# Cross-attention over image and text context, then a top-k routed decoder layer

A Trainium2 kernel in raw Bass, and a series of changes to it. Each change is traced through the code, then its result is given.

The kernel first walks 32 batches through `over_batches`, a software pipeline that normalises `x`, attends to image and text keys, adds the residual and scores each token. It ranks the scores, gathers the 448 selected tokens by indirect DMA as four chunks of 112 rows, and runs one decoder layer on them: rotary attention with 16 query and 8 key/value heads, then a gated MLP whose result is mixed with the token by a sigmoid gate and scattered to the output. Many matmul operands are split into a rounded part made by the scalar engine and a remainder made by GpSimd or the vector engine, and `mm3` sums three products in PSUM. The eight PSUM banks are one tensor, `ps`, reused by each stage. Each engine has its own queue, and semaphores such as `val_full`, `val_ready` and `gate_step` order work between them.

## The inputs

The reference program's inputs, by name, type and shape:

~~~text
x: float32 [32, 112, 512]
ctx_2048: float32 [32, 375, 512]
L0_xattn_q_w: float32 [512, 512]
L0_xattn_q_b: float32 [512]
L0_xattn_k_w: float32 [512, 512]
L0_xattn_k_b: float32 [512]
L0_xattn_v_w: float32 [512, 512]
L0_xattn_v_b: float32 [512]
L0_xattn_k_img_w: float32 [512, 512]
L0_xattn_k_img_b: float32 [512]
L0_xattn_v_img_w: float32 [512, 512]
L0_xattn_v_img_b: float32 [512]
L0_xattn_o_w: float32 [512, 512]
L0_xattn_o_b: float32 [512]
L0_xattn_norm_q_w: float32 [512]
L0_xattn_norm_k_w: float32 [512]
L0_xattn_norm_k_img_w: float32 [512]
L0_ffn_w_router: float32 [512]
L0_ffn_wq: float32 [512, 2048]
L0_ffn_bq: float32 [2048]
L0_ffn_wk: float32 [512, 1024]
L0_ffn_bk: float32 [1024]
L0_ffn_wv: float32 [512, 1024]
L0_ffn_bv: float32 [1024]
L0_ffn_wo: float32 [2048, 512]
L0_ffn_w_gate: float32 [512, 2048]
L0_ffn_w_up: float32 [512, 2048]
L0_ffn_w_down: float32 [2048, 512]
L0_ffn_ln1_w: float32 [512]
L0_ffn_ln2_w: float32 [512]
~~~

## The kernel

This version passes the check below. Parts that the changes do not touch are left out, as marked.

~~~python
from contextlib import ExitStack
import concourse.bass as bass
from concourse import mybir
ACT = mybir.ActivationFunctionType
ALU = mybir.AluOpType
AX = mybir.AxisListType
F32 = mybir.dt.float32
F32R = mybir.dt.float32r
BF16 = mybir.dt.bfloat16
B, L, D = 32, 112, 512
IMG, CTX = 257, 375
TXT = CTX - IMG
NH, HD = 16, 32
P = 128
KC = D // P
GH = P // HD
NG = NH // GH
IMG_MAIN = IMG - 1
TAIL = TXT
NKEY = CTX + 1
CHUNK_C = TXT + 1
CTXC = TXT + IMG_MAIN
TOK_ROWS = (L, TXT, P, P)
KEY_AT = (None, 0, TAIL + 1, TAIL + 1 + P)
LN_EPS, RMS_EPS = 1e-5, 1e-6
SCALE = HD ** -0.5
CTX_PARTS = (slice(0, TXT), slice(TXT, CTXC))
CHUNKS = [(0, CHUNK_C), (CHUNK_C, P), (CHUNK_C + P, P)]
TOPK = max(1, int(L * 0.125))
S = B * TOPK
NC = S // L
BPC = B // NC
FH, FKV, FD = 16, 8, 128
FF = 2048
FC = FF // P
FSCALE = FD ** -0.5
HALF = FD // 2
LAG = 3
MASKED = -1e30
FAR = 1000.0
def build(nc, t, out):
    with ExitStack() as ctx:
        def sb(name, shape, dt=F32):
            return ctx.enter_context(nc.sbuf_tensor(name, shape, dt))
        def sem(name):
            return ctx.enter_context(nc.semaphore(name))
        ps = ctx.enter_context(nc.psum_tensor("ps", [P, 8, 512], F32))
        bank0, bank1 = ps[:, 0, :], ps[:, 1, :]
        vtail_dram = nc.dram_tensor("vtail_dram", (B, D), F32, kind="Internal").ap()
        xh_dram = nc.dram_tensor("xh_dram", (B * L, 2 * D), F32, kind="Internal").ap()
        score_dram = nc.dram_tensor("score_dram", (B, L), F32, kind="Internal").ap()
# ... lines 52 to 62 left out
        def p1(name, shape, dt=F32):
            return phase1.enter_context(nc.sbuf_tensor(name, shape, dt))
        W = ["k", "q", "k_img", "v_img", "v", "o"]
# ... lines 66 to 137 left out
        ring = [raw_weights.enter_context(nc.sbuf_tensor(f"ring{j}", [P, 4 * FF], F32)) for j in range(3)]
        raw_weights.close()
        ring_lo = [sb(f"ring_lo{j}", [P, 4 * FF], F32R) for j in range(3)]
        def parts(rings):
            whole = [r[:].rearrange("p (c n) -> p c n", c=KC) for r in rings]
            half = [rings[1][:, 2 * FF * e:2 * FF * (e + 1)].rearrange("p (c n) -> p c n", c=KC) for e in range(2)]
            return whole[0], half[0], half[1], whole[0], whole[1], rings[2][:].rearrange("p (c n) -> p c n", c=FC)
# ... lines 145 to 159 left out
        over_hT = under_hT.enter_context(nc.sbuf_tensor("over_hT", [P, KC, S], F32))
# ... lines 161 to 163 left out
        hT_lo = over_normed.enter_context(nc.sbuf_tensor("hT_lo", [P, KC, S], F32R))
# ... lines 165 to 169 left out
        def tk(name, shape, dt=F32):
            return topk.enter_context(nc.sbuf_tensor(name, shape, dt))
# ... lines 172 to 178 left out
        qT = qk.enter_context(nc.sbuf_tensor("qT", [P, FH, S], F32))
        kT = qk.enter_context(nc.sbuf_tensor("kT", [P, FKV, S], F32))
# ... lines 181 to 183 left out
        m_prod = mlp.enter_context(nc.sbuf_tensor("m_prod", [P, 2, S], F32))
        m_hi = mlp.enter_context(nc.sbuf_tensor("m_hi", [P, 2, S], F32R))
        m_lo = mlp.enter_context(nc.sbuf_tensor("m_lo", [P, 2, S], F32R))
        down_hi = mlp.enter_context(nc.sbuf_tensor("down_hi", [P, 3, D], F32R))
        mlp.enter_context(nc.sbuf_tensor("mlp_gap", [P, FH * S - 6 * S - 3 * D], F32))
        gate_up_hi = mlp.enter_context(nc.sbuf_tensor("gate_up_hi", [P, 3, 2, KC, P], F32R))
# ... lines 190 to 192 left out
        head_hi = over_vals.enter_context(nc.sbuf_tensor("head_hi", [P, 4, KC, FD], F32R))
# ... lines 194 to 255 left out
        def slot1(n, k):
            return 4 * n - 1 + k if not isinstance(n, int) or n else k
        def o_slot(i):
            return 4 * i + 6 if not isinstance(i, int) or i < B - 1 else 4 * B - 1
        def proj_slot(n, k):
            return (b0_full, b0_done, bank0, 4 * n + k // 2) if k % 2 == 0 else (b1_full, b1_done, bank1, slot1(n, k // 2))
        def over_batches(eng, pre, body):
            pre()
            body(0, 1, 2, None)
            body(1, 2, 3, 0)
            with eng.Fori(2, B - 2) as i:
                body(i, i + 1, i + 2, i - 1)
            body(B - 2, B - 1, None, B - 3)
            body(B - 1, None, None, B - 2)
        PIECES = 2 * len(W)
        def head_weights(h):
            if h < FH + FKV:
                w, lo, cols = (wq, wq_lo, slice(h * FD, (h + 1) * FD)) if h < FH else (wk, wk_lo, slice((h - FH) * FD, (h - FH + 1) * FD))
                return w[:, :, cols], lo[:, :, cols], head_hi[:, h % 4]
            cols = slice(512 * (h - FH - FKV), 512 * (h - FH - FKV + 1))
            return wv[:, :, cols], wv_lo[:, :, cols], wv_hi[:, :, cols]
        @block.sync
        def _(sp):
            def load_x(m):
                sp.dma_start(x_in[:], t["x"][bass.ds(m, 1)].rearrange("o t d -> t (o d)")).then_inc(x_loaded, 16)
            def load_ctx(n):
                sp.dma_start(ctx_raw[:], t["ctx"][bass.ds(n, 1)].rearrange("o p c n -> p (o c) n")).then_inc(ctx_loaded, 16)
            def load_piece(j):
                sp.dma_start(stage[:, j % 2, :], t["w_" + W[j // 2]].rearrange(
                    "(c p) o -> p c o", p=P)[:, 2 * (j % 2):2 * (j % 2) + 2, :]).then_inc(piece_loaded[j % 2], 16)
            def load_tail(n):
                sp.dma_start(v_last[TXT:TXT + 1, :], vtail_dram[bass.ds(n, 1)]).then_inc(vtail_loaded, 16)
# ... lines 288 to 303 left out
                def load_rows(names, loaded):
                    for dst, name in names:
                        sp.dma_start(dst, t[name].partition_broadcast(dst.shape[0])).then_inc(loaded, 16)
# ... lines 307 to 366 left out
        def _(pool):
            def split_ctx(n):
                for part, cols in enumerate(CTX_PARTS):
                    pool.wait_ge(ctx_hi_done, 2 * n + part + 1)
                    nc.gpsimd.tensor_tensor(ctx_lo[:, :, cols], ctx_raw[:, :, cols], ctx_hi[:, :, cols].bitcast(F32), ALU.subtract).then_inc(ctx_lo_done, 1)
            def normalise_x(m):
                pool.wait_ge(ln1_step, 2 * m + 2)
                nc.gpsimd.tensor_tensor(ln1_var[:], ln1_mv[:, 1:2], ln_eps[0:L], ALU.add).then_inc(ln1_fixed, 1)
                pool.wait_ge(ln1_fixed, 3 * m + 1)
                nc.gpsimd.tensor_tensor(ln1_rstd[:], ln1_var[:], neg_half[0:L], ALU.pow).then_inc(ln1_fixed, 1)
                pool.wait_ge(ln1_fixed, 3 * m + 2)
                pool.sem_inc(passed, 1)
                nc.gpsimd.tensor_scalar(ln1_shift[:], ln1_mv[:, 0:1], ln1_rstd[:], -1.0, ALU.mult, ALU.mult).then_inc(ln1_fixed, 1)
                pool.wait_ge(ln1_fixed, 3 * m + 3)
                pool.sem_inc(passed, 1)
                nc.gpsimd.tensor_scalar(xn[:], x_in[:], ln1_rstd[:], ln1_shift[:], ALU.mult, ALU.add).then_inc(xn_ready, 1)
            def normalise_h(p):
                pool.wait_ge(ln2_step, 2 * p + 2)
                nc.gpsimd.tensor_tensor(ln2_var[:], ln2_mv[:, 1:2], ln_eps[0:L], ALU.add).then_inc(ln2_fixed, 1)
                pool.wait_ge(ln2_fixed, 3 * p + 1)
                nc.gpsimd.tensor_tensor(ln2_rstd[:], ln2_var[:], neg_half[0:L], ALU.pow).then_inc(ln2_fixed, 1)
                pool.wait_ge(ln2_fixed, 3 * p + 2)
                pool.sem_inc(passed, 1)
                nc.gpsimd.tensor_scalar(ln2_shift[:], ln2_mv[:, 0:1], ln2_rstd[:], -1.0, ALU.mult, ALU.mult).then_inc(ln2_fixed, 1)
                pool.wait_ge(ln2_fixed, 3 * p + 3)
                pool.sem_inc(passed, 1)
                nc.gpsimd.tensor_scalar(xh[:, 1], xh[:, 0], ln2_rstd[:], ln2_shift[:], ALU.mult, ALU.add).then_inc(h_ready, 1)
            def inverse_rms(n, k):
                pool.wait_ge(sq_done, 4 * n + k + 1)
                nc.gpsimd.tensor_tensor(rstd1[:, k:k + 1], sq_sum[:, k:k + 1], neg_half[:], ALU.pow).then_inc(rms_inv, 1)
            def output(p):
                pool.wait_ge(score_ready, p + 1)
                nc.gpsimd.tensor_tensor(out_sb[:], xh[:, 0], xh[:, 1], ALU.add).then_inc(out_ready, 1)
            def residual(i):
                pool.wait_ge(xres_loaded, 16 * i + 16)
                nc.gpsimd.tensor_tensor(xh[:, 0], xh[:, 0], out_bias[:], ALU.add).then_inc(xres_ready, 1)
            def pre():
                nc.gpsimd.memset(ident[:], 0.0)
# ... lines 405 to 432 left out
                pool.wait_ge(tail_step, 1)
                nc.gpsimd.tensor_tensor(rstd1[0:B, 4:5], sq_sum[0:B, 4:5], rms_eps[0:B], ALU.add).then_inc(tail_step, 1)
                pool.wait_ge(tail_step, 2)
                nc.gpsimd.tensor_tensor(sq_sum[0:B, 4:5], rstd1[0:B, 4:5], neg_half[0:B], ALU.pow).then_inc(tail_step, 1)
# ... lines 437 to 452 left out
                if p is None:
                    pool.wait_ge(rows_ready, 2)
                residual(i)
                if n is not None:
                    inverse_rms(n, 3)
            over_batches(pool, pre, body)
            normalise_h(B - 1)
            output(B - 1)
            def weights_lo(h):
                pool.wait_ge(w_hi_done, h + 1)
                w, lo, hi = head_weights(h)
                nc.gpsimd.tensor_tensor(lo, w, hi.bitcast(F32), ALU.subtract).then_inc(w_lo_done, 1)
            for h in range(4):
                weights_lo(h)
            pool.wait_ge(tok_ready, 1)
            for c in range(NC):
                nc.gpsimd.indirect_dma_start(xh_sel[:, c].rearrange("l a d -> l (a d)"), None, xh_dram,
                                             bass.IndirectOffsetOnAxis(ap=tok[:, c:c + 1], axis=0)).then_inc(gathered[c], 16)
            pool.wait_ge(rope_ready, 4)
            nc.gpsimd.memset(causal[:], 0.0)
            nc.gpsimd.memset(ident_bf[:], 0.0).then_inc(consts2, 1)
            pool.wait_ge(consts2, 1)
            nc.gpsimd.affine_select(out=causal[:], in_=causal[:], compare_op=ALU.is_ge, fill=MASKED, base=0,
                                    pattern=[[-1, L]], channel_multiplier=1)
            nc.gpsimd.affine_select(out=ident_bf[:], in_=ident_bf[:], compare_op=ALU.not_equal, fill=1.0, base=0,
                                    pattern=[[-1, L]], channel_multiplier=1).then_inc(consts2, 1)
            def rotate(h):
                pool.wait_ge(head_read, h + 1)
                dst = qT[:, h, :] if h < FH else kT[:, h - FH, :]
                nc.gpsimd.tensor_tensor(dst, dst, rows4[:, h % 4], ALU.add).then_inc(head_ready, 1)
            for h in range(FH + FKV):
                if h + 4 < FH + FKV + 2:
                    weights_lo(h + 4)
                rotate(h)
            def gate_up_rest(j):
                pool.wait_ge(gate_up_hi_done, j + 1)
                for e, (w, lo) in enumerate(((w_gate, w_gate_lo), (w_up, w_up_lo))):
                    cols = slice(j * P, (j + 1) * P)
                    last = nc.gpsimd.tensor_tensor(lo[:, :, cols], w[:, :, cols], gate_up_hi[:, j % 3, e].bitcast(F32), ALU.subtract)
                last.then_inc(gate_up_lo_done, 1)
# ... lines 493 to 499 left out
            for c in range(NC):
                pool.wait_ge(final_ready, c + 1)
                nc.gpsimd.indirect_dma_start(out.rearrange("b l d -> (b l) d"), bass.IndirectOffsetOnAxis(ap=tok[:, c:c + 1], axis=0),
                                             keep[:, c], None).then_inc(scattered, 16)
            pool.wait_ge(scattered, 16 * NC)
        @block.scalar
        def _(act):
            def split_ctx(n, part):
                cols = CTX_PARTS[part]
                if part == 0:
                    act.wait_ge(ctx_loaded, 16 * n + 16)
                nc.scalar.activation(ctx_hi[:, :, cols], ctx_raw[:, :, cols], ACT.Copy).then_inc(ctx_hi_done, 1)
            def x_hi(n):
                act.wait_ge(xT_full, n + 1)
                nc.scalar.activation(xT_hi[:], ps[:, 6, 0:KC * L].rearrange("p (c l) -> p c l", c=KC), ACT.Copy).then_inc(xT_hi_done, 1)
            def squares(n, k):
                rows = TOK_ROWS[k]
                _, done, _, slot = proj_slot(n, k)
                act.wait_ge(done, slot + 1)
                if not isinstance(n, int) or n or k:
                    act.wait_ge(sq_done, 4 * n + k)
                nc.scalar.activation(sq_junk[0:rows], proj[0:rows, k, :], ACT.Square, scale=D ** -0.5,
                                     accum_out=sq_sum[0:rows, k:k + 1]).then_inc(sq_done, 1)
            def scale_q(n):
                act.wait_ge(rms_inv, 4 * n + 1)
                nc.scalar.activation(proj[0:L, 0, 0:D], proj[0:L, 0, 0:D], ACT.Copy, scale=rstd1[0:L, 0:1]).then_inc(q_scaled, 1)
            def split_kq(n):
                act.wait_ge(turned, 4 * n + 1)
# ... lines 528 to 538 left out
            def turn_top(i, e):
                act.wait_ge(top_full, 2 * i + e + 1)
                nc.scalar.activation(topT[e][:], ps[:, 7, e * L:(e + 1) * L], ACT.Copy).then_inc(topT_ready, 1)
            def exps(i, g):
                act.wait_ge(st_full, 4 * i + g + 1)
                if g >= 2:
                    act.wait_ge(pv_full, 4 * i + g - 1)
                nc.scalar.activation(prob[0:CHUNK_C, g % 2, 0, :].rearrange("p (j q) -> p j q", j=GH),
                                     ps[0:CHUNK_C, 2:6, 0:L], ACT.Exp).then_inc(exp_done, 1)
                nc.scalar.activation(prob[:, g % 2, 1:3, :].rearrange("p c (j q) -> p j c q", j=GH),
                                     ps[:, 2:6, L:3 * L].rearrange("p j (c q) -> p j c q", c=2), ACT.Exp).then_inc(exp_done, 1)
            def value_image(n, k):
                full, done, slot, bank, dst = ((b0_full, b0_done, 4 * n + 2, bank0, v_a), (b1_full, b1_done, slot1(n, 2), bank1, v_b))[k]
                act.wait_ge(full, slot + 1)
                if not isinstance(n, int) or n:
                    act.wait_ge(pv_full, 4 * n)
                nc.scalar.activation(dst[:], bank, ACT.Copy).then_inc(done, 1)
            def value_text(i):
                act.wait_ge(b0_full, 4 * i + 4)
                nc.scalar.activation(v_txt[0:TXT], bank0[0:TXT], ACT.Copy).then_inc(b0_done, 1)
            def o_hi(i):
                act.wait_ge(pv_done, 4 * i + 4)
                nc.scalar.activation(oT_hi[:], oT, ACT.Copy).then_inc(oT_hi_done, 1)
            def pre():
# ... lines 563 to 565 left out
                def piece(j):
                    act.wait_ge(piece_loaded[j % 2], 16 * (j // 2) + 16)
                    nc.scalar.activation(w_hi[W[j // 2]][:, 2 * (j % 2):2 * (j % 2) + 2, :],
                                         stage[:, j % 2, :].rearrange("p (c o) -> p c o", c=2), ACT.Copy).then_inc(piece_hi, 1)
# ... lines 570 to 586 left out
                act.wait_ge(sq_done, 4)
                nc.scalar.activation(sq_junk[0:B, 0:D], tail_proj, ACT.Square, scale=D ** -0.5, accum_out=sq_sum[0:B, 4:5]).then_inc(tail_step, 1)
                for j in range(10, PIECES):
                    piece(j)
# ... lines 591 to 628 left out
            def token_roots(k):
                act.wait_ge(sums_ready, k + 1)
                nc.scalar.activation(rstd[:], sums[:], ACT.Sqrt, bias=rms_eps[0:L], scale=1.0 / D).then_inc(root_ready, 1)
            def hT_scaled(k, at):
                act.wait_ge(fvec_loaded, 32)
                for kc in range(KC):
                    act.wait_ge(hT_full, KC * k + kc + 1)
                    nc.scalar.activation(hT_hi[:, kc, :], ps[:, 4 + kc, 0:S], ACT.Copy, scale=fvec[:, at + kc:at + kc + 1]).then_inc(hT_hi_done, 1)
            def weights_hi(h):
                act.wait_ge(ring_loaded[0 if h < FH else 1], 16 if h < FH else 32)
                if 4 <= h < FH + FKV:
                    act.wait_ge(head_full, h - 3)
                if h >= FH + FKV:
                    act.wait_ge(head_full, FH)
                w, _, hi = head_weights(h)
                nc.scalar.activation(hi, w, ACT.Copy).then_inc(w_hi_done, 1)
            for h in range(4):
                weights_hi(h)
            act.wait_ge(rope_full, 2)
            for k, table in enumerate((cos, sin)):
                nc.scalar.activation(table[:], ps[:, 2 + k, 0:S], ACT.Copy).then_inc(rope_ready, 1)
            for k, table in enumerate((cos_k, sin_k)):
                nc.scalar.activation(table[:], ps[:, 2 + k, 0:S], ACT.Copy, scale=FSCALE).then_inc(rope_ready, 1)
            token_roots(0)
            hT_scaled(0, FH + FKV)
# ... lines 654 to 664 left out
            for k in range(FH * NC + LAG):
                if k < FH * NC:
                    c = k % NC
                    n_keys = (c + 1) * L
                    act.wait_ge(top_ready, k + 1)
                    if k > LAG:
                        act.wait_ge(pT_full, k - LAG)
                    nc.scalar.activation(prob2[:, k % (LAG + 1), 0:n_keys], ps[0:L, c, 0:n_keys], ACT.Exp, bias=neg_top[:, c:c + 1],
                                         accum_out=prob_sum[:, c:c + 1]).then_inc(prob_ready, 1)
                if k >= LAG:
                    turn_evac(k - LAG)
            def gate_up_rounded(j):
                if j >= 3:
                    act.wait_ge(mlp_full, j - 2)
                for e, w in enumerate((w_gate, w_up)):
                    last = nc.scalar.activation(gate_up_hi[:, j % 3, e], w[:, :, j * P:(j + 1) * P], ACT.Copy)
                last.then_inc(gate_up_hi_done, 1)
            def hidden_rounded(j):
                act.wait_ge(hid_ready, j + 1)
                if j >= 2:
                    act.wait_ge(down_step, j - 1)
                nc.scalar.activation(m_hi[:, j % 2, :], m_prod[:, j % 2, :], ACT.Copy).then_inc(m_hi_done, 1)
            act.wait_ge(gate_step, NC)
            nc.scalar.activation(gate_e[:], sel_score[:], ACT.Exp, scale=-1.0).then_inc(gate_exp, 1)
            act.wait_ge(attn_full, FH)
            act.wait_ge(ring_loaded[0], 32)
            act.wait_ge(ring_loaded[1], 48)
            gate_up_rounded(0)
            gate_up_rounded(1)
            token_roots(1)
            hT_scaled(1, FH + FKV + KC)
            for j in range(FC):
                if j + 2 < FC:
                    gate_up_rounded(j + 2)
                act.wait_ge(mlp_full, j + 1)
                if j >= 2:
                    act.wait_ge(hid_ready, j - 1)
                nc.scalar.activation(silu_e[:, j % 2, :], ps[:, 2 * (j % 2), 0:S], ACT.Exp, scale=-1.0).then_inc(silu_exp, 1)
                if j:
                    hidden_rounded(j - 1)
                if j == 0:
                    act.wait_ge(ring_loaded[2], 32)
# ... lines 707 to 711 left out
        def _(dve):
            def ln1(m):
                dve.wait_ge(x_loaded, 16 * m + 16)
                nc.vector.bn_stats(ln1_stats[:], x_in[:]).then_inc(ln1_step, 1)
                dve.wait_ge(ln1_step, 2 * m + 1)
                dve.sem_inc(passed, 1)
                nc.vector.bn_aggr(ln1_mv[:], ln1_stats[:]).then_inc(ln1_step, 1)
            def x_rest(n):
                dve.wait_ge(xT_hi_done, n + 1)
                nc.vector.tensor_tensor(xT_lo[:], ps[:, 6, 0:KC * L].rearrange("p (c l) -> p c l", c=KC),
                                        xT_hi[:].bitcast(F32), ALU.subtract).then_inc(xT_lo_done, 1)
            def add_bias(n, k):
                rows, bias = TOK_ROWS[k], (q_bias, k_bias, ki_bias, ki_bias)[k]
                full, done, bank, slot = proj_slot(n, k)
                dve.wait_ge(full, slot + 1)
                nc.vector.tensor_tensor(proj[0:rows, k, 0:D], bank[0:rows], bias[0:rows], ALU.add).then_inc(done, 1)
            def scale_k(n, k):
                rows = TOK_ROWS[k]
                dve.wait_ge(rms_inv, 4 * n + k + 1)
                nc.vector.scalar_tensor_tensor(proj[0:rows, k, 0:D], proj[0:rows, k, 0:D], rstd1[0:rows, k:k + 1],
                                               (w_txt if k == 1 else w_img)[0:rows], ALU.mult, ALU.mult).then_inc(scaled, 1)
            def tail_keys(n):
                dve.wait_ge(turned, 4 * n + 1)
                nc.vector.tensor_copy(k_hi[:, :, TAIL:TAIL + 1], k_tail_hi[:, :, bass.ds(n, 1)])
                nc.vector.tensor_copy(k_all[:, :, TAIL:TAIL + 1], k_tail[:, :, bass.ds(n, 1)]).then_inc(k_tail_done, 1)
            def group_max(i, g):
                dve.wait_ge(s_full, 4 * i + g + 1)
                if g % 2 == 0:
                    dve.wait_ge(top_full, 2 * i - 1 + g // 2 if not isinstance(i, int) or i else 0)
                rows = top[g // 2][:].rearrange("l (j r) -> l j r", j=GH)
                nc.vector.tensor_reduce(rows[:, :, 2 * g], ps[0:L, 2:6, 0:TXT], AX.X, ALU.max)
                nc.vector.tensor_reduce(rows[:, :, 2 * g + 1], ps[0:L, 2:6, TAIL:CTX], AX.X, ALU.max).then_inc(s_done, 1)
            def normalise(i, g):
                dve.wait_ge(pv_full, 4 * i + g + 1)
                bank = ps[:, 6 + g % 2, 0:4 * L].rearrange("p (k q) -> p k q", k=4)
                nc.vector.reciprocal(rec[:], bank[:, 2:4]).then_inc(norm_step, 1)
                dve.wait_ge(norm_step, 8 * i + 2 * g + 1)
                nc.vector.tensor_tensor(o_two[:], bank[:, 0:2], rec[:], ALU.mult).then_inc(norm_step, 1)
                dve.wait_ge(norm_step, 8 * i + 2 * g + 2)
                if g == 0 and (not isinstance(i, int) or i):
                    dve.wait_ge(oT_lo_done, i)
                nc.vector.tensor_tensor(oT[:, g], o_two[:, 0], o_two[:, 1], ALU.add).then_inc(pv_done, 1)
            def o_rest(i):
                dve.wait_ge(oT_hi_done, i + 1)
                nc.vector.tensor_tensor(oT_lo[:], oT, oT_hi[:].bitcast(F32), ALU.subtract).then_inc(oT_lo_done, 1)
            def add_residual(p):
                dve.wait_ge(b1_full, o_slot(p) + 1)
                dve.wait_ge(xres_ready, p + 1)
                nc.vector.tensor_tensor(xh[:, 0], bank1[0:L], xh[:, 0], ALU.add).then_inc(b1_done, 1)
            def ln2(p):
                dve.wait_ge(b1_done, o_slot(p) + 1)
                nc.vector.bn_stats(ln2_stats[:], xh[:, 0]).then_inc(ln2_step, 1)
                dve.wait_ge(ln2_step, 2 * p + 1)
                dve.sem_inc(passed, 1)
                nc.vector.bn_aggr(ln2_mv[:], ln2_stats[:]).then_inc(ln2_step, 1)
            def ranks(q):
                dve.wait_ge(score_row_loaded, 16 * q + 16)
                nc.vector.scalar_tensor_tensor(equal, score_row[:], score_now[:], later[:], ALU.is_equal, ALU.mult).then_inc(rank_step, 1)
                dve.wait_ge(rank_step, q + 1)
                nc.vector.scalar_tensor_tensor(equal, score_row[:], score_now[:], equal, ALU.is_ge, ALU.subtract,
                                               accum_out=rank[:, bass.ds(q, 1)]).then_inc(rank_done, 1)
            def score(p):
                dve.wait_ge(h_ready, p + 1)
                dve.wait_ge(out_stored, 16 * p + 16)
                nc.vector.scalar_tensor_tensor(score_junk[:], xh[:, 1], 1.0, wr[:], ALU.mult, ALU.mult,
                                               accum_out=score_now[:]).then_inc(score_ready, 1)
            def pre():
                ln1(0)
# ... lines 780 to 784 left out
                def piece(j):
                    dve.wait_ge(piece_hi, j + 1)
                    c2 = slice(2 * (j % 2), 2 * (j % 2) + 2)
                    nc.vector.tensor_tensor(w_lo[W[j // 2]][:, c2, :], stage[:, j % 2, :].rearrange("p (c o) -> p c o", c=2),
                                            w_hi[W[j // 2]][:, c2, :].bitcast(F32), ALU.subtract).then_inc(piece_lo, 1)
# ... lines 790 to 831 left out
                dve.wait_ge(out_rows_loaded, 16 * 2)
                nc.vector.tensor_tensor(out_bias[:], ps[0:L, 7, :], out_bias[:], ALU.add).then_inc(rows_ready, 1)
            def body(i, n, m, p):
                group_max(i, 0)
# ... lines 836 to 880 left out
            dve.wait_ge(before_full, 1)
            nc.vector.scalar_tensor_tensor(before[:], chosen[:], -FAR, ps[0:L, 0, 0:B], ALU.mult, ALU.add).then_inc(rank_step, 1)
            dve.wait_ge(rank_step, B + 1)
            nc.vector.tensor_tensor(slot_hot[:], before[:].unsqueeze(2).to_broadcast([L, B, TOPK]),
                                    slot_far[:].unsqueeze(1).to_broadcast([L, B, TOPK]), ALU.is_equal).then_inc(hot_ready, 1)
            dve.wait_ge(tok_full, 1)
            nc.vector.tensor_tensor(tok[:], ps[0:L, 1, 0:NC], token_base[:], ALU.add).then_inc(tok_ready, 1)
            def normalise_tokens(k, src):
                dve.wait_ge(root_ready, k + 1)
                nc.vector.reciprocal(rstd[:], rstd[:]).then_inc(rstd_ready, 1)
                dve.wait_ge(rstd_ready, k + 1)
                for c in range(NC):
                    nc.vector.tensor_scalar(normed[:, c], src(c), rstd[:, c:c + 1], None, ALU.mult).then_inc(normed_ready, 1)
            for c in range(NC):
                dve.wait_ge(gathered[c], 16)
# ... lines 896 to 900 left out
            def hT_rest(k, at):
                dve.wait_ge(hT_full, KC * k + KC)
                dve.wait_ge(fvec_loaded, 32)
                for kc in range(KC):
                    dve.wait_ge(hT_hi_done, KC * k + kc + 1)
                    nc.vector.scalar_tensor_tensor(hT_lo[:, kc, :], ps[:, 4 + kc, 0:S], fvec[:, at + kc:at + kc + 1],
                                                   hT_hi[:, kc, :].bitcast(F32), ALU.mult, ALU.subtract).then_inc(hT_ready, 1)
            hT_rest(0, FH + FKV)
            dve.wait_ge(rope_ready, 4)
            for h in range(FH + FKV):
                dve.wait_ge(head_full, h + 1)
                if h >= 4:
                    dve.wait_ge(head_ready, h - 3)
                head, bias = ps[:, h % 2, 0:S], fvec[:, h:h + 1]
                dst = qT[:, h, :] if h < FH else kT[:, h - FH, :]
                c_, s_ = (cos, sin) if h < FH else (cos_k, sin_k)
                r = rows4[:, h % 4]
                nc.vector.scalar_tensor_tensor(r[0:HALF], head[HALF:P], bias[HALF:P], s_[HALF:P], ALU.add, ALU.mult)
                nc.vector.scalar_tensor_tensor(r[HALF:P], head[0:HALF], bias[0:HALF], s_[0:HALF], ALU.add, ALU.mult)
                nc.vector.scalar_tensor_tensor(dst, head, bias, c_[:], ALU.add, ALU.mult).then_inc(head_read, 1)
            dve.wait_ge(fvec_loaded, 32)
            for k in range(2 * NC):
                dve.wait_ge(val_full, k + 1)
                half = slice(512 * (k // NC), 512 * (k // NC) + 512)
                nc.vector.tensor_tensor(vals[:, k % NC, half], ps[0:L, 6 + k % 2, :], bv_row[:, half], ALU.add).then_inc(val_ready, 1)
            def scale_probs(k):
                c = k % NC
                dve.wait_ge(prob_ready, k + 1)
                nc.vector.reciprocal(prob_sum[:, c:c + 1], prob_sum[:, c:c + 1]).then_inc(inv_ready, 1)
                dve.wait_ge(inv_ready, k + 1)
                part = prob2[:, k % (LAG + 1), 0:(c + 1) * L]
                nc.vector.tensor_scalar(part, part, prob_sum[:, c:c + 1], None, ALU.mult).then_inc(prob_scaled, 1)
            for k in range(FH * NC + LAG + 3):
                c = k % NC
                if k < FH * NC:
                    dve.wait_ge(att_full, k + 1)
                    nc.vector.tensor_reduce(neg_top[:, c:c + 1], ps[0:L, c, 0:(c + 1) * L], AX.X, ALU.max, negate=True).then_inc(top_ready, 1)
                if 1 <= k <= FH * NC:
                    scale_probs(k - 1)
                h = (k - LAG - 2) // NC - 1
                if (k - LAG - 2) % NC == 0 and h >= 0:
                    dve.wait_ge(attn_full, h + 1)
                    nc.vector.tensor_copy(attnT[:, h, :], ps[:, 6 + h % 2, 0:S]).then_inc(attn_ready, 1)
            for c in range(NC):
                if c:
                    dve.wait_ge(gate_step, c)
                nc.vector.scalar_tensor_tensor(rows4[0:L].rearrange("l a s -> l (a s)")[:, 0:D], xh_sel[:, c, 1], 1.0, wr[:],
                                               ALU.mult, ALU.mult, accum_out=sel_score[:, c:c + 1]).then_inc(gate_step, 1)
            dve.wait_ge(gate_exp, 1)
            nc.vector.tensor_scalar(gate_e[:], gate_e[:], 1.0, None, ALU.add).then_inc(gate_step, 1)
            dve.wait_ge(gate_step, NC + 1)
            nc.vector.reciprocal(gate[:], gate_e[:]).then_inc(gate_step, 1)
            dve.wait_ge(gate_step, NC + 2)
            nc.vector.tensor_scalar(gate_e[:], gate[:], -1.0, 1.0, ALU.mult, ALU.add).then_inc(gate_step, 1)
            dve.wait_ge(gate_step, NC + 3)
            for c in range(NC):
                last = nc.vector.scalar_tensor_tensor(keep[:, c], xh_sel[:, c, 1], gate_e[:, c:c + 1], xh_sel[:, c, 0], ALU.mult, ALU.add)
            last.then_inc(gate_step, 1)
            for c in range(NC):
                dve.wait_ge(mid_full, c + 1)
                nc.vector.tensor_tensor(x_mid[:, c], ps[0:L, c, :], xh_sel[:, c, 1], ALU.add).then_inc(mid_ready, 1)
            for c in range(NC):
                dve.wait_ge(mid_ready, c + 1)
                last = nc.vector.scalar_tensor_tensor(normed[:, c], x_mid[:, c], 1.0, x_mid[:, c], ALU.mult, ALU.mult,
                                                      accum_out=sums[:, c:c + 1])
            last.then_inc(sums_ready, 1)
            dve.wait_ge(sums_ready, 2)
            normalise_tokens(1, lambda c: x_mid[:, c])
            hT_rest(1, FH + FKV + KC)
            def hidden_rest(j):
                dve.wait_ge(m_hi_done, j + 1)
                if j >= 2:
                    dve.wait_ge(down_step, j - 1)
                nc.vector.tensor_tensor(m_lo[:, j % 2, :], m_prod[:, j % 2, :], m_hi[:, j % 2, :].bitcast(F32), ALU.subtract).then_inc(m_lo_done, 1)
            for j in range(FC):
                e = silu_e[:, j % 2, :]
                g, u = (ps[:, 2 * (j % 2) + a, 0:S] for a in range(2))
                dve.wait_ge(silu_exp, j + 1)
                nc.vector.tensor_scalar(e, e, 1.0, None, ALU.add).then_inc(silu_step, 1)
                dve.wait_ge(silu_step, 3 * j + 1)
                nc.vector.reciprocal(e, e).then_inc(silu_step, 1)
                dve.wait_ge(silu_step, 3 * j + 2)
                nc.vector.tensor_tensor(silu_g[:, j % 2, :], g, e, ALU.mult).then_inc(silu_step, 1)
                dve.wait_ge(silu_step, 3 * j + 3)
                nc.vector.tensor_tensor(m_prod[:, j % 2, :], u, silu_g[:, j % 2, :], ALU.mult).then_inc(hid_ready, 1)
                if j:
                    hidden_rest(j - 1)
            hidden_rest(FC - 1)
            dve.wait_ge(gate_step, NC + 4)
            for c in range(NC):
                dve.wait_ge(down_full, c + 1)
                nc.vector.tensor_tensor(x_mid[:, c], ps[0:L, 4 + c, :], x_mid[:, c], ALU.add).then_inc(sum_ready, 1)
                dve.wait_ge(sum_ready, c + 1)
                nc.vector.scalar_tensor_tensor(keep[:, c], x_mid[:, c], gate[:, c:c + 1], keep[:, c], ALU.mult, ALU.add).then_inc(final_ready, 1)
        @block.tensor
        def _(pe):
            def mm3(o_, a_hi, a_lo, b_hi, b_lo, start, stop):
                nc.tensor.matmul(o_, a_hi, b_hi, start=start, stop=False)
                nc.tensor.matmul(o_, a_hi, b_lo, start=False, stop=False)
                return nc.tensor.matmul(o_, a_lo, b_hi, start=False, stop=stop)
            def project(o_, a_hi, a_lo, cols, w, chunks=range(KC)):
                for kc in chunks:
                    last = mm3(o_, a_hi[:, kc, cols], a_lo[:, kc, cols], w_hi[w][:, kc, :], w_lo[w][:, kc, :], kc == 0, kc == KC - 1)
                return last
            def transpose_x(n):
                pe.wait_ge(xn_ready, n + 1)
                for c in range(KC):
                    last = nc.tensor.transpose(ps[:, 6, c * L:(c + 1) * L], xn[:, c * P:(c + 1) * P], ident[0:L, 0:L])
                last.then_inc(xT_full, 1)
            def bank_free(n, k):
                _, done, _, slot = proj_slot(n, k)
                if not isinstance(n, int) or n or k > 1:
                    pe.wait_ge(done, slot)
            def queries(n):
                pe.wait_ge(xT_lo_done, n + 1)
                bank_free(n, 0)
                project(bank0[0:L], xT_hi, xT_lo, slice(0, L), "q").then_inc(b0_full, 1)
            def keys(n, k):
                cols, w, rows = ((slice(0, TXT), "k", TXT), (slice(TXT, TXT + P), "k_img", P), (slice(TXT + P, CTXC), "k_img", P))[k]
                if k < 2:
                    pe.wait_ge(ctx_lo_done, 2 * n + k + 1)
                bank_free(n, k + 1)
                full, _, bank, _ = proj_slot(n, k + 1)
                project(bank[0:rows], ctx_hi, ctx_lo, cols, w).then_inc(full, 1)
            def turn(n, k):
                rows = TOK_ROWS[k]
# ... lines 1027 to 1033 left out
            def values(n, k):
                cols, w, rows = ((slice(TXT, TXT + P), "v_img", P), (slice(TXT + P, CTXC), "v_img", P), (slice(0, TXT), "v", TXT))[k]
                full, done, slot, bank = ((b0_full, b0_done, 4 * n + 2, bank0), (b1_full, b1_done, slot1(n, 2), bank1), (b0_full, b0_done, 4 * n + 3, bank0))[k]
                pe.wait_ge(done, slot)
                project(bank[0:rows], ctx_hi, ctx_lo, cols, w).then_inc(full, 1)
            def output(i):
                pe.wait_ge(b1_done, o_slot(i))
                pe.wait_ge(oT_lo_done, i + 1)
                project(bank1[0:L], oT_hi, oT_lo, slice(0, L), "o").then_inc(b1_full, 1)
# ... lines 1043 to 1052 left out
            def turn_top(i, e):
                pe.wait_ge(s_done, 4 * i + 2 * e + 2)
                if e:
                    pe.wait_ge(topT_ready, 2 * i + 1)
                nc.tensor.transpose(ps[:, 7, e * L:(e + 1) * L], top[e][:], ident[0:L, 0:L]).then_inc(top_full, 1)
# ... lines 1058 to 1179 left out
            def turn_tokens(k):
                pe.wait_ge(normed_ready, NC * k + NC)
                for kc in range(KC):
                    for c in range(NC):
                        last = nc.tensor.transpose(ps[:, 4 + kc, c * L:(c + 1) * L], normed[:, c, kc * P:(kc + 1) * P], ident[0:L, 0:L])
                    last.then_inc(hT_full, 1)
            turn_tokens(0)
            pe.wait_ge(hT_ready, KC)
            for h in range(FH + FKV):
                pe.wait_ge(w_lo_done, h + 1)
                if h >= 2:
                    pe.wait_ge(head_read, h - 1)
                _, lo, hi = head_weights(h)
                for kc in range(KC):
                    last = mm3(ps[:, h % 2, 0:S], hi[:, kc, :], lo[:, kc, :], hT_hi[:, kc, :], hT_lo[:, kc, :], kc == 0, kc == KC - 1)
                last.then_inc(head_full, 1)
            for k in range(2 * NC):
                half, c = k // NC, k % NC
                pe.wait_ge(w_lo_done, FH + FKV + half + 1)
                if k >= 2:
                    pe.wait_ge(val_ready, k - 1)
                _, lo, hi = head_weights(FH + FKV + half)
                cols = slice(c * L, (c + 1) * L)
                for kc in range(KC):
                    last = mm3(ps[0:L, 6 + k % 2, :], hT_hi[:, kc, cols], hT_lo[:, kc, cols], hi[:, kc, :], lo[:, kc, :], kc == 0, kc == KC - 1)
                last.then_inc(val_full, 1)
            def att(k):
                h, c = k // NC, k % NC
                if c == 0:
                    pe.wait_ge(head_ready, FH + h // 2 + 1)
                if k >= NC:
                    pe.wait_ge(prob_ready, k - NC + 1)
                o_ = ps[0:L, c, 0:(c + 1) * L]
                nc.tensor.matmul(o_, qT[:, h, c * L:(c + 1) * L], kT[:, h // 2, 0:(c + 1) * L], start=True, stop=False)
                nc.tensor.matmul(o_[:, c * L:(c + 1) * L], ident_bf[:], causal[:], start=False, stop=True).then_inc(att_full, 1)
            def turn_probs(k):
                c = k % NC
                pe.wait_ge(prob_scaled, k + 1)
                if k >= 2:
                    pe.wait_ge(pT_ready, k - 1)
                for b in range(c + 1):
                    last = nc.tensor.transpose(ps[0:L, 4 + k % 2, b * L:(b + 1) * L], prob2[:, k % (LAG + 1), b * L:(b + 1) * L], ident[0:L, 0:L])
                last.then_inc(pT_full, 1)
            def weigh(h):
                pe.wait_ge(pT_ready, NC * h + NC)
                if h == 0:
                    pe.wait_ge(val_ready, 2 * NC)
                if h >= 2:
                    pe.wait_ge(attn_ready, h - 1)
                for b in range(NC):
                    last = nc.tensor.matmul(ps[:, 6 + h % 2, b * L:S], vals[:, b, (h // 2) * FD:(h // 2 + 1) * FD], probT[h % 2][:, b, b * L:S],
                                            start=b == 0, stop=b == NC - 1)
                last.then_inc(attn_full, 1)
            pe.wait_ge(consts2, 2)
            for k in range(FH * NC + LAG + 2):
                if k < FH * NC:
                    att(k)
                if LAG <= k < FH * NC + LAG:
                    turn_probs(k - LAG)
                if k > NC + LAG and (k - LAG) % NC == 1:
                    weigh((k - LAG) // NC - 1)
            pe.wait_ge(ring_loaded[2], 16)
            pe.wait_ge(attn_ready, FH)
            for c in range(NC):
                for h in range(FH):
                    last = nc.tensor.matmul(ps[0:L, c, :], attnT[:, h, c * L:(c + 1) * L], wo[:, h, :], start=h == 0, stop=h == FH - 1)
                last.then_inc(mid_full, 1)
            turn_tokens(1)
            pe.wait_ge(hT_ready, 2 * KC)
            pe.wait_ge(mid_ready, NC)
            def down(j):
                pe.wait_ge(m_lo_done, j + 1)
                pe.wait_ge(down_lo_done, j + 1)
# ... lines 1253 to 1272 left out
def kernel(**inputs):
# ... lines 1274 to 1279 left out
    def columns(v):
        return v.reshape(KC, P).T
# ... lines 1282 to 1311 left out
    for k, v in arrays.items():
        feeds[f"in_{k}_dram"] = v
        t[k] = nc.dram_tensor(f"in_{k}_dram", v.shape, mybir.dt.from_np(v.dtype), kind="ExternalInput").ap()
    out = nc.dram_tensor("out_dram", (B, L, D), F32, kind="ExternalOutput").ap()
# ... lines 1316 to 1319 left out
~~~

## The check

Each version is built for the chip and then run in the instruction-level simulator with its race detector on. The run must end, and the outputs must be finite and agree with the reference within bounds. A version can fail by a data race (a PSUM bank conflict among them), a semaphore race, a deadlock, NaN or inf, wrong values, a read of memory that it has not written, or a refusal by the build. The simulator fills memory that was never written with NaN and refuses most reads of bytes that still belong to an earlier tile.

## Change 1, to the kernel above

~~~diff
--- before.py
+++ after.py
@@ -468,7 +468,7 @@
             for c in range(NC):
                 nc.gpsimd.indirect_dma_start(xh_sel[:, c].rearrange("l a d -> l (a d)"), None, xh_dram,
                                              bass.IndirectOffsetOnAxis(ap=tok[:, c:c + 1], axis=0)).then_inc(gathered[c], 16)
-            pool.wait_ge(rope_ready, 4)
+            pool.wait_ge(rope_ready, 2)
             nc.gpsimd.memset(causal[:], 0.0)
             nc.gpsimd.memset(ident_bf[:], 0.0).then_inc(consts2, 1)
             pool.wait_ge(consts2, 1)
~~~

The change lets the GpSimd queue start its memsets of `causal` and `ident_bf` when `rope_ready` reaches two instead of four. Two things are to be checked: whether `rope_ready` at two implies that every earlier reader of the bytes under `causal` and `ident_bf` has finished, and whether the copies into `cos_k` and `sin_k`, which may still be running, touch none of those bytes.

On the scalar queue `act.wait_ge(rope_full, 2)` stands before four copies, into `cos`, `sin`, `cos_k` and `sin_k`, each adding one to `rope_ready`. A count of two already lies behind the `rope_full` wait; four adds only the completion of the last two copies. Those read `ps[:, 2 + k, 0:S]`. The Trainium skill's PSUM page states that GpSimd cannot access PSUM, so `causal` and `ident_bf`, its operands, lie in SBUF. The two copies read none of their bytes, and no earlier reader loses its ordering.

The copies write `cos_k` and `sin_k`, which the vector loop reads from head 16 on. Head 16 waits for `head_ready` at 13, raised by `rotate(12)`, which GpSimd reaches only after both memsets. The kernel as it stands fills the tables before the memsets and reads them afterwards, so they have bytes of their own and a late copy meets no memset. Their reader keeps its own `dve.wait_ge(rope_ready, 4)`, and every `rotate` follows a `head_read` raised behind that wait.

Verdict: it passes the check.

Result: the version passed the check.

## Change 2, to the kernel above

~~~diff
--- before.py
+++ after.py
@@ -1222,8 +1222,6 @@
                 last.then_inc(pT_full, 1)
             def weigh(h):
                 pe.wait_ge(pT_ready, NC * h + NC)
-                if h == 0:
-                    pe.wait_ge(val_ready, 2 * NC)
                 if h >= 2:
                     pe.wait_ge(attn_ready, h - 1)
                 for b in range(NC):
@@ -1231,6 +1229,7 @@
                                             start=b == 0, stop=b == NC - 1)
                 last.then_inc(attn_full, 1)
             pe.wait_ge(consts2, 2)
+            pe.wait_ge(val_ready, 2 * NC)
             for k in range(FH * NC + LAG + 2):
                 if k < FH * NC:
                     att(k)
~~~

The change moves the tensor queue's wait for `val_ready` to reach `2 * NC` from `weigh(0)` to just before the attention loop. Two things are to be checked: whether `val_ready` can reach `2 * NC` without any instruction that the tensor queue issues after the new wait, and whether every `weigh` matmul still follows the last addition into `vals` and its reads of banks 6 and 7.

`val_ready` is raised once by each of the eight vector additions, and addition `k` waits only for `val_full` at `k + 1` beyond its place in the queue. All eight `val_full` increments sit on value groups that the tensor queue issues before the new wait. Group 7 has itself waited for `val_ready` at 6, so only additions 6 and 7 can be outstanding, and they need counts 7 and 8. In the vector queue the first `dve.wait_ge(att_full, k + 1)` comes after the additions. The count therefore reaches `2 * NC` = 8 with no attention matmul issued.

Every `weigh` call lies inside the loop that follows the new wait, on the same tensor queue. Its matmuls read `vals` and write `ps[:, 6 + h % 2, b * L:S]`. A `val_ready` of 8 says that additions 0 to 7 have finished, so both halves of `vals` are filled and the last reads of banks 6 and 7 are over. `weigh(0)` still has its `pT_ready` wait for 4, and from head 2 on `attn_ready` protects the bank being reused. The attention loop merely starts later.

Verdict: it passes the check.

Result: the version passed the check.

## Change 3, to the kernel above

~~~diff
--- before.py
+++ after.py
@@ -922,7 +922,7 @@
             for k in range(2 * NC):
                 dve.wait_ge(val_full, k + 1)
                 half = slice(512 * (k // NC), 512 * (k // NC) + 512)
-                nc.vector.tensor_tensor(vals[:, k % NC, half], ps[0:L, 6 + k % 2, :], bv_row[:, half], ALU.add).then_inc(val_ready, 1)
+                nc.vector.tensor_tensor(vals[:, k % NC, half], ps[0:L, 2 + k % 2, :], bv_row[:, half], ALU.add).then_inc(val_ready, 1)
             def scale_probs(k):
                 c = k % NC
                 dve.wait_ge(prob_ready, k + 1)
@@ -1201,7 +1201,7 @@
                 _, lo, hi = head_weights(FH + FKV + half)
                 cols = slice(c * L, (c + 1) * L)
                 for kc in range(KC):
-                    last = mm3(ps[0:L, 6 + k % 2, :], hT_hi[:, kc, cols], hT_lo[:, kc, cols], hi[:, kc, :], lo[:, kc, :], kc == 0, kc == KC - 1)
+                    last = mm3(ps[0:L, 2 + k % 2, :], hT_hi[:, kc, cols], hT_lo[:, kc, cols], hi[:, kc, :], lo[:, kc, :], kc == 0, kc == KC - 1)
                 last.then_inc(val_full, 1)
             def att(k):
                 h, c = k // NC, k % NC
~~~

The change moves the value projections from PSUM banks 6 and 7 to banks 2 and 3, in both the matmuls and the vector additions into `vals`. Two things are to be checked: whether the scalar engine's copies of the rope tables out of banks 2 and 3 finish before the projections write there, and whether `att(2)` and `att(3)` write those banks only after the last additions into `vals` have read them.

The scalar queue's rope copies read banks 2 and 3 and raise `rope_ready` to 4. The vector queue waits for that 4 before its head loop, and the tensor queue waits on that loop's `head_read` before it reaches the value groups. The copies are therefore over when group 0 writes bank 2.

At the far end, group 7 waits for `val_ready` at 6, which covers additions 0 to 5. Addition 6 reads all 512 columns of bank 2 once `val_full` is 7, and addition 7 reads bank 3. The tensor queue goes on to `att`: it waits for `consts2` at 2 and `head_ready` at 17, both raised by GpSimd from work ahead of the additions. The `prob_ready` wait begins at `k >= NC`, and the `val_ready` wait for 8 belongs to `weigh(0)`, issued in iteration 8.

So `att(2)` may write columns 0 to 335 of bank 2, partitions 0 to 111, while addition 6 still has to read them. Nothing orders the pair; `att(3)` and addition 7 share the fault on bank 3. The Trainium skill's PSUM page says the hardware does not arbitrate such an overlap, so `vals` can be spoiled on a chip too.

Verdict: it fails with a data race.

Result: the version failed with a data race.

~~~text
PsumBankConflict: PSUM bank conflict (core 0): DVE READ(ps) and the earlier PE WRITE(ps) both use PSUM bank 2, partitions 0-31, and nothing orders them: the earlier instruction is PE instruction #11908 and engine DVE is only synchronized with PE instructions through #11891. Two engines may not access one 2048-byte PSUM bank within the same 32-partition quadrant at the same time, reads included and whether or not their bytes overlap (here partitions 0-111 on PE and 0-111 on DVE): the bank is one single-ported RAM per partition and the hardware does not arbitrate. On trn2 the NEFF runs to completion and NRT reports TRAINIUM_NC_ERROR_TYPE_PSUM_COLLISION (NRT_EXEC_COMPLETED_WITH_ERR, code 1004), a colliding read can return corrupted data and a colliding Activation or DVE write is mostly dropped; measured for every pairing of a PE write, an Activation read or write and a DVE read or write in one block, clean across quadrants and across banks. Order the two with a semaphore wait, or put them on different banks. (neuron-cc's scheduler fences such pairs, in a pass concourse does not run; Tile serializes the accesses to each PSUM bank.)
[cut]
~~~
